# Vector-engine waits and the y operand in the Householder step of the tridiagonal reduction

A Trainium2 kernel in raw Bass, reviewed for correctness before it was run.

## The reference

~~~python
import numpy as np
import jax
import jax.numpy as jnp
def _softmax(x, axis=-1):
    return jax.nn.softmax(x, axis=axis)
def _gelu(x):
    return jax.nn.gelu(x, approximate=True)
def _silu(x):
    return jax.nn.silu(x)
def _sigmoid(x):
    return jax.nn.sigmoid(x)
def _layernorm(x, axis=-1, eps=1e-05):
    m = jnp.mean(x, axis=axis, keepdims=True)
    v = jnp.var(x, axis=axis, keepdims=True)
    return (x - m) / jnp.sqrt(v + eps)
def _scatter_add(tgt, idx, src, axis=0):
    return tgt.at[idx].add(src)
def _segment_sum(src, seg, n):
    return jax.ops.segment_sum(src, seg, n)
kernel_name = 'mk_adj_resnorm_d4_adj_r2_e51247'
def setup_inputs(seed: int=0):
    np.random.seed(seed)
    _w = jnp.asarray
    def _rec_inputs():
        import jax
        import jax.numpy as jnp
        _gk = jax.random.key(seed)
        x = -0.000125 + 0.9999 * jax.random.normal(jax.random.fold_in(_gk, 1), (16, 512, 128), jnp.float32)
        _a = jax.random.bernoulli(jax.random.fold_in(_gk, 2), 0.03125, (512, 512))
        _a = jnp.logical_or(_a, jnp.swapaxes(_a, -1, -2))
        _a = jnp.logical_or(_a, jnp.eye(512, dtype=bool))
        _af = _a.astype(jnp.float32)
        _af = _af * jax.random.uniform(jax.random.fold_in(_gk, 3), (512, 512), jnp.float32, 0.05, 0.000488281)
        adj = _af
        return (x, adj)
    x, adj = _rec_inputs()
    def _L0_gnn_setup():
        import jax, jax.numpy as jnp
        import numpy as np
        B, T, D, H = (64, 1024, 128, 128)
        MAX_SKIP = 4
        def _lstm_last(Wih, Whh, bih, bhh, xs):
            N, _, Hd = xs.shape
            bias = bih + bhh
            def step(carry, x_t):
                h, c = carry
                g = x_t @ Wih.T + h @ Whh.T + bias
                i, f, gg, o = jnp.split(g, 4, axis=-1)
                c = jax.nn.sigmoid(f) * c + jax.nn.sigmoid(i) * jnp.tanh(gg)
                h = jax.nn.sigmoid(o) * jnp.tanh(c)
                return ((h, c), None)
            init = (jnp.zeros((N, Hd), xs.dtype), jnp.zeros((N, Hd), xs.dtype))
            (h_last, _), _ = jax.lax.scan(step, init, jnp.swapaxes(xs, 0, 1))
            return h_last
        key = jax.random.key(seed)
        ks = jax.random.split(key, 8)
        s = 0.05
        x = jax.random.normal(ks[0], (B, T, D), jnp.float32)
        adj = jax.random.uniform(ks[1], (T, T), jnp.float32) / T
        Wg0 = jax.random.normal(ks[2], (D, H), jnp.float32) * s
        bg0 = jnp.zeros((H,), jnp.float32)
        Wg1 = jax.random.normal(ks[3], (H, H), jnp.float32) * s
        bg1 = jnp.zeros((H,), jnp.float32)
        Wih = jax.random.normal(ks[4], (MAX_SKIP, 4 * H, H), jnp.float32) * s
        Whh = jax.random.normal(ks[5], (MAX_SKIP, 4 * H, H), jnp.float32) * s
        bih = jax.random.normal(ks[6], (MAX_SKIP, 4 * H), jnp.float32) * s
        bhh = jax.random.normal(ks[7], (MAX_SKIP, 4 * H), jnp.float32) * s
        return dict(x=x, adj=adj, Wg0=Wg0, bg0=bg0, Wg1=Wg1, bg1=bg1, Wih=Wih, Whh=Whh, bih=bih, bhh=bhh)
    _L0_gnn_all = _L0_gnn_setup()
    _L0_gnn_in = {k: v for k, v in _L0_gnn_all.items() if k in ('Wg0', 'bg0', 'Wg1', 'bg1', 'Wih', 'Whh', 'bih', 'bhh')}
    del _L0_gnn_all
    def _L1_gnn_setup():
        import jax, jax.numpy as jnp
        import numpy as np
        N_STEPS = 8
        SPATIAL_SCALE = 1.0
        key = jax.random.key(seed)
        ks = jax.random.split(key, 6)
        B, N, D = (32, 512, 128)
        x = jax.random.normal(ks[0], (B, N, D), dtype=jnp.float32)
        adj_mx = jax.random.uniform(ks[1], (N, N), dtype=jnp.float32) / N
        alpha_train = jnp.ones((N,), dtype=jnp.float32)
        w = jnp.eye(D, dtype=jnp.float32) + 0.01 * jax.random.normal(ks[2], (D, D), dtype=jnp.float32)
        d = jax.random.uniform(ks[3], (D,), dtype=jnp.float32)
        fc_in_w = jax.random.normal(ks[4], (D, D), dtype=jnp.float32) * (1.0 / np.sqrt(D))
        fc_in_b = jnp.zeros((D,), dtype=jnp.float32)
        return {'x': x, 'adj_mx': adj_mx, 'alpha_train': alpha_train, 'w': w, 'd': d, 'fc_in_w': fc_in_w, 'fc_in_b': fc_in_b, 'vt': 0}
    _L1_gnn_all = _L1_gnn_setup()
    _L1_gnn_in = {k: v for k, v in _L1_gnn_all.items() if k in ('alpha_train', 'w', 'd', 'fc_in_w', 'fc_in_b')}
    del _L1_gnn_all
    def _L2_gnn_setup():
        import jax, jax.numpy as jnp
        import numpy as np
        B, N, D_IN, HID, D_OUT = (64, 512, 128, 128, 128)
        key = jax.random.key(seed)
        kf, ka, kw1, kw2 = jax.random.split(key, 4)
        features = jax.random.normal(kf, (B, N, D_IN), dtype=jnp.float32)
        A = jax.random.uniform(ka, (N, N), dtype=jnp.float32)
        A = 0.5 * (A + A.T)
        lim1 = float(np.sqrt(6.0 / (D_IN + HID)))
        lim2 = float(np.sqrt(6.0 / (HID + D_OUT)))
        W1 = jax.random.uniform(kw1, (D_IN, HID), minval=-lim1, maxval=lim1, dtype=jnp.float32)
        b1 = jnp.zeros((HID,), jnp.float32)
        W2 = jax.random.uniform(kw2, (HID, D_OUT), minval=-lim2, maxval=lim2, dtype=jnp.float32)
        b2 = jnp.zeros((D_OUT,), jnp.float32)
        return {'features': features, 'A': A, 'W1': W1, 'b1': b1, 'W2': W2, 'b2': b2}
    _L2_gnn_all = _L2_gnn_setup()
    _L2_gnn_in = {k: v for k, v in _L2_gnn_all.items() if k in ('W1', 'b1', 'W2', 'b2')}
    del _L2_gnn_all
    def _L3_gnn_setup():
        import jax, jax.numpy as jnp
        import numpy as np
        BT, N, D, HEADS, E = (512, 64, 128, 4, 256)
        LRELU_SLOPE = 0.2
        EPS = 1e-08
        key = jax.random.key(seed)
        ks = jax.random.split(key, 8)
        d = D
        return {'H': jax.random.normal(ks[0], (BT, N, d), jnp.float32), 'W_lin': jax.random.normal(ks[1], (d, d), jnp.float32) / np.sqrt(d).astype(np.float32), 'W_val': jax.random.normal(ks[2], (d, d), jnp.float32) / np.sqrt(d).astype(np.float32), 'a': jax.random.normal(ks[3], (HEADS, d // HEADS), jnp.float32), 'W_out': jax.random.normal(ks[4], (d, d), jnp.float32) / np.sqrt(d).astype(np.float32), 'A0': jax.random.uniform(ks[5], (N, N), jnp.float32), 'src': jax.random.randint(ks[6], (E,), 0, N, jnp.int32), 'dst': jax.random.randint(ks[7], (E,), 0, N, jnp.int32)}
    _L3_gnn_all = _L3_gnn_setup()
    _L3_gnn_in = {k: v for k, v in _L3_gnn_all.items() if k in ('W_lin', 'W_val', 'a', 'W_out', 'src', 'dst')}
    del _L3_gnn_all
    return {'x': x, 'adj': adj, 'L0_gnn_Wg0': _L0_gnn_in['Wg0'], 'L0_gnn_bg0': _L0_gnn_in['bg0'], 'L0_gnn_Wg1': _L0_gnn_in['Wg1'], 'L0_gnn_bg1': _L0_gnn_in['bg1'], 'L0_gnn_Wih': _L0_gnn_in['Wih'], 'L0_gnn_Whh': _L0_gnn_in['Whh'], 'L0_gnn_bih': _L0_gnn_in['bih'], 'L0_gnn_bhh': _L0_gnn_in['bhh'], 'L1_gnn_alpha_train': _L1_gnn_in['alpha_train'], 'L1_gnn_w': _L1_gnn_in['w'], 'L1_gnn_d': _L1_gnn_in['d'], 'L1_gnn_fc_in_w': _L1_gnn_in['fc_in_w'], 'L1_gnn_fc_in_b': _L1_gnn_in['fc_in_b'], 'L2_gnn_W1': _L2_gnn_in['W1'], 'L2_gnn_b1': _L2_gnn_in['b1'], 'L2_gnn_W2': _L2_gnn_in['W2'], 'L2_gnn_b2': _L2_gnn_in['b2'], 'L3_gnn_W_lin': _L3_gnn_in['W_lin'], 'L3_gnn_W_val': _L3_gnn_in['W_val'], 'L3_gnn_a': _L3_gnn_in['a'], 'L3_gnn_W_out': _L3_gnn_in['W_out'], 'L3_gnn_src': _L3_gnn_in['src'], 'L3_gnn_dst': _L3_gnn_in['dst']}
def reference(x, adj, L0_gnn_Wg0, L0_gnn_bg0, L0_gnn_Wg1, L0_gnn_bg1, L0_gnn_Wih, L0_gnn_Whh, L0_gnn_bih, L0_gnn_bhh, L1_gnn_alpha_train, L1_gnn_w, L1_gnn_d, L1_gnn_fc_in_w, L1_gnn_fc_in_b, L2_gnn_W1, L2_gnn_b1, L2_gnn_W2, L2_gnn_b2, L3_gnn_W_lin, L3_gnn_W_val, L3_gnn_a, L3_gnn_W_out, L3_gnn_src, L3_gnn_dst):
    import jax
    import jax.numpy as jnp
    def _L0_gnn_ref(x, adj, Wg0, bg0, Wg1, bg1, Wih, Whh, bih, bhh):
        import jax, jax.numpy as jnp
        import numpy as np
        B, T, D, H = (64, 1024, 128, 128)
        MAX_SKIP = 4
        def _lstm_last(Wih, Whh, bih, bhh, xs):
            N, _, Hd = xs.shape
            bias = bih + bhh
            def step(carry, x_t):
                h, c = carry
                g = x_t @ Wih.T + h @ Whh.T + bias
                i, f, gg, o = jnp.split(g, 4, axis=-1)
                c = jax.nn.sigmoid(f) * c + jax.nn.sigmoid(i) * jnp.tanh(gg)
                h = jax.nn.sigmoid(o) * jnp.tanh(c)
                return ((h, c), None)
            init = (jnp.zeros((N, Hd), xs.dtype), jnp.zeros((N, Hd), xs.dtype))
            (h_last, _), _ = jax.lax.scan(step, init, jnp.swapaxes(xs, 0, 1))
            return h_last
        h = jax.nn.relu(jnp.einsum('ts,bsh->bth', adj, x @ Wg0 + bg0))
        h = jax.nn.relu(jnp.einsum('ts,bsh->bth', adj, h @ Wg1 + bg1))
        Bv, Tv, Hd = h.shape
        for p in range(1, MAX_SKIP + 1):
            nw = Tv // p
            wins = h[:, :nw * p, :].reshape(Bv * nw, p, Hd)
            last = _lstm_last(Wih[p - 1], Whh[p - 1], bih[p - 1], bhh[p - 1], wins)
            idx = jnp.arange(nw) * p + (p - 1)
            h = h.at[:, idx, :].set(last.reshape(Bv, nw, Hd))
        return h
    def _L1_gnn_ref(x, adj_mx, alpha_train, w, d, fc_in_w, fc_in_b, vt):
        import jax, jax.numpy as jnp
        import numpy as np
        N_STEPS = 8
        SPATIAL_SCALE = 1.0
        x0 = jax.lax.stop_gradient(x)
        h = jnp.einsum('bnd,ed->bne', x, fc_in_w) + fc_in_b
        alph = jax.nn.sigmoid(alpha_train)[:, None]
        d_clamped = jnp.clip(d, 0.0, 1.0)
        w_eff = w * d_clamped @ w.T
        dt = jnp.float32(SPATIAL_SCALE / N_STEPS)
        def euler_step(h, _):
            ax = jnp.einsum('nm,bmd->bnd', adj_mx, h)
            f = alph * 0.5 * (ax - h) + h @ w_eff - h + x0
            return (h + dt * f, None)
        h, _ = jax.lax.scan(euler_step, h, None, length=N_STEPS)
        return h
    def _L2_gnn_ref(features, A, W1, b1, W2, b2):
        import jax, jax.numpy as jnp
        import numpy as np
        B, N, D_IN, HID, D_OUT = (64, 512, 128, 128, 128)
        deg = jnp.sum(A, axis=0) + jnp.sum(A, axis=1) - jnp.diagonal(A)
        d_inv_sqrt = jnp.where(deg > 0, jax.lax.rsqrt(deg), 0.0)
        L = jnp.diag(deg) - A
        L_norm = d_inv_sqrt[:, None] * L * d_inv_sqrt[None, :]
        _, U = jnp.linalg.eigh(L_norm)
        agg = jnp.einsum('mn,bnd->bmd', U.T, features)
        h = jax.nn.relu(agg @ W1 + b1)
        out = h @ W2 + b2
        return jnp.einsum('nm,bmd->bnd', U, out)
    def _L3_gnn_ref(H, W_lin, W_val, a, W_out, A0, src, dst):
        import jax, jax.numpy as jnp
        import numpy as np
        BT, N, D, HEADS, E = (512, 64, 128, 4, 256)
        LRELU_SLOPE = 0.2
        EPS = 1e-08
        bt, n, d = H.shape
        h, dh = a.shape
        Xq = (H @ W_lin.T).reshape(bt, n, h, dh)
        Xv = (H @ W_val.T).reshape(bt, n, h, dh)
        Qs = Xq[:, src]
        Kt = Xq[:, dst]
        e = jnp.einsum('behd,hd->beh', jax.nn.leaky_relu(Qs + Kt, LRELU_SLOPE), a)
        e = e + jnp.log(A0[src, dst] + EPS)[None, :, None]
        e_t = e.transpose(1, 0, 2)
        m = jax.ops.segment_max(e_t, src, num_segments=n)
        ex = jnp.exp(e_t - m[src])
        denom = jax.ops.segment_sum(ex, src, num_segments=n)
        attn = ex / denom[src]
        Vt = Xv[:, dst].transpose(1, 0, 2, 3)
        Y = jax.ops.segment_sum(attn[..., None] * Vt, src, num_segments=n)
        Y = Y.transpose(1, 0, 2, 3).reshape(bt, n, d)
        return Y @ W_out.T
    x = _layernorm(x + _L0_gnn_ref(x, adj, L0_gnn_Wg0, L0_gnn_bg0, L0_gnn_Wg1, L0_gnn_bg1, L0_gnn_Wih, L0_gnn_Whh, L0_gnn_bih, L0_gnn_bhh), axis=-1)
    x = _layernorm(x + _L1_gnn_ref(x, adj, L1_gnn_alpha_train, L1_gnn_w, L1_gnn_d, L1_gnn_fc_in_w, L1_gnn_fc_in_b, 0), axis=-1)
    x = _layernorm(x + _L2_gnn_ref(x, adj, L2_gnn_W1, L2_gnn_b1, L2_gnn_W2, L2_gnn_b2), axis=-1)
    x = _layernorm(x + _L3_gnn_ref(x, L3_gnn_W_lin, L3_gnn_W_val, L3_gnn_a, L3_gnn_W_out, adj, L3_gnn_src, L3_gnn_dst), axis=-1)
    return x
_drawn_inputs = setup_inputs
def setup_inputs(seed=0):
    import zlib
    import numpy as np
    out = dict(_drawn_inputs(seed))
    spreads = {'L0_gnn_bg0': (0.0, 0.8),
     'L0_gnn_bg1': (0.0, 0.8),
     'L1_gnn_alpha_train': (1.0, 0.6),
     'L1_gnn_fc_in_b': (0.0, 0.1),
     'L2_gnn_b1': (0.0, 0.1),
     'L2_gnn_b2': (0.0, 0.1)}
    factors = {'L0_gnn_Wg0': 8.0, 'L0_gnn_Wg1': 6.73, 'L0_gnn_Wih': 3.879, 'L0_gnn_Whh': 8.0}
    for name, (base, spread) in spreads.items():
        noise = np.random.default_rng([zlib.crc32(name.encode()), seed]).standard_normal(out[name].shape)
        drawn = base * np.exp(spread * noise) if base else spread * noise
        out[name] = jnp.asarray(drawn.astype(out[name].dtype))
    for name, factor in factors.items():
        out[name] = (out[name] * factor).astype(out[name].dtype)
    return out
~~~

## The kernel before

This version failed with a data race:

~~~text
RaceCondition: Single-core race (core 0)
READ(inv_mask) without proper synchronization with prior op WRITE(inv_mask) which is DVE instruction #67, but this READ is only synchronized with DVE instructions through #66.
Prior Instruction I-255 : DVE TensorScalarPtr wait:S[tri_dve_did]>=15 out=[dt.float32@inv_mask_set:[[4, 128], [1, 4]]] in=[dt.float32@below_set+1:[[2048, 128], [512, 4]], dt.float32@sc_set+3:[[8, 128], [1, 1]]] op0=AluOpType.mult reverse0=False op1=AluOpType.bypass reverse1=False apply_transpose=False is_tensor_scalar_addr=False is_scalar_tensor_tensor=False is_tensor_tensor_scan=False negate_second_output=False  update:S[tri_dve_did]++1
Current Instruction I-258 : DVE TensorScalarPtr wait:S[tri_dve_did]>=16 out=[dt.float32@x_scaled_set:[[4, 128], [1, 4]]] in=[dt.float32@vwv_set+1:[[560, 128], [140, 4]], dt.float32@sc_set+4:[[8, 128], [1, 1]], dt.float32@inv_mask_set:[[4, 128], [1, 4]]] op0=AluOpType.mult reverse0=False op1=AluOpType.mult reverse1=False apply_transpose=False is_tensor_scalar_addr=False is_scalar_tensor_tensor=True is_tensor_tensor_scan=False negate_second_output=False  update:S[tri_dve_did]++1
~~~

Parts that the change does not touch are left out, as marked.

~~~python
from contextlib import ExitStack
import concourse.bass as bass
from concourse import mybir
F32 = mybir.dt.float32
I32 = mybir.dt.int32
ALU = mybir.AluOpType
ACT = mybir.ActivationFunctionType
AX = mybir.AxisListType
ds = bass.ds
P = 128
N = 512
C = N // P
B = 16
D = 128
TINY = 1e-30
HOUSE = N - 2
class Link:
    def __init__(self, eng, sem, lag=0):
        self.eng, self.sem, self.lag, self.n = eng, sem, lag, 0
    def __call__(self, ins):
        self.n += 1
        ins.then_inc(self.sem, 1)
# ... lines 23 to 43 left out
def allocators(nc, ctx):
    def sb(name, shape, dt=F32):
        return ctx.enter_context(nc.sbuf_tensor(name, shape, dt))
    def ps(name, shape, dt=F32):
        return ctx.enter_context(nc.psum_tensor(name, shape, dt))
    def sem(name):
        return ctx.enter_context(nc.semaphore(name))
# ... lines 51 to 110 left out
            for c in range(C):
                link(dve.tensor_tensor(dsel[:, c, :], k.adj[:, c, c * P:(c + 1) * P], k.ident[:], ALU.mult))
            link(dve.tensor_reduce(diag, dsel[:], AX.X, ALU.add))
            for c in range(C):
                dve.wait_ge(turn_ready, c + 1)
                dve.tensor_copy(k.adj_t[:, c, :], turned[:, c % 2, :]).then_inc(turn_used, 1)
            dve.wait_ge(turn_used, C)
            link(dve.tensor_reduce(cols, k.adj_t[:], AX.X, ALU.add))
            link(dve.tensor_tensor(deg, rows, cols, ALU.add))
            link(dve.tensor_tensor(deg, deg, diag, ALU.subtract))
            link(dve.tensor_scalar(good, deg, 0.0, None, ALU.is_gt))
            link(dve.tensor_tensor(deg, deg, good, ALU.mult))
            link(dve.tensor_tensor(deg, deg, good, ALU.subtract))
            dve.tensor_scalar(deg, deg, 1.0, None, ALU.add).then_inc(deg_ready, 1)
            dve.wait_ge(root_ready, 1)
            link(dve.reciprocal(inv, root))
            link(dve.tensor_tensor(inv, inv, deg, ALU.mult))
            link(dve.tensor_tensor(root, root, inv, ALU.add))
            link(dve.tensor_scalar(root, root, 0.5, None, ALU.mult))
            link(dve.reciprocal(inv, root))
            link(dve.tensor_tensor(inv, inv, good, ALU.mult))
            for c in range(C):
                dve.tensor_scalar(dsel[:, c, :], k.ident[:], inv[:, c:c + 1], None, ALU.mult).then_inc(diag_ready, 1)
            link(dve.tensor_tensor(k.neg[:], k.adj[:], k.adj_t[:], ALU.add))
            link(dve.tensor_scalar(tmp, good, -1.0, 1.0, ALU.mult, ALU.add))
            link(dve.tensor_scalar(inv, inv, 0.5, None, ALU.mult))
            dve.wait_ge(row_ready, 1)
            for c in range(C):
                link(dve.scalar_tensor_tensor(out=k.neg[:, c, :], in0=k.neg[:, c, :], scalar=inv[:, c:c + 1],
                                              in1=dinv_row[:], op0=ALU.mult, op1=ALU.mult))
            for c in range(C):
                here = k.neg[:, c, c * P:(c + 1) * P]
                link(dve.scalar_tensor_tensor(out=here, in0=k.ident[:], scalar=tmp[:, c:c + 1], in1=here,
                                              op0=ALU.mult, op1=ALU.add))
NB = 32
DELTA = 2.0 ** -50
def tridiagonal(nc, k):
    with ExitStack() as ctx:
        sb, ps, sem = allocators(nc, ctx)
        BF16 = mybir.dt.bfloat16
        PARTS = 3
        A = sb("A", [P, C, N])
        parts = sb("A_parts", [P, PARTS, C, N], BF16)
        rest = sb("rest", [P, C, N])
        below = sb("below", [P, C, N])
        first = sb("first", [P, C, N])
        vwv = sb("vwv", [P, C, NB + 3, 4])
        x_parts = sb("x_parts", [P, C, PARTS], BF16)
        x_rest = sb("x_rest", [P, C])
        prod = sb("prod_x", [P, C, 2 * NB])
        xx = sb("xx", [P, 2, C])
        xx_sum = sb("xx_sum", [P, 2])
        prod_e = sb("prod_e", [P, C, 2 * NB + 1])
        corr_ae = sb("corr_ae", [P, 2, C])
        v_y_ae = sb("v_y_ae", [P, 2, C, PARTS + 1])
        y = sb("y", [P, C])
        to_y = sb("to_y", [P, C])
        inv_mask = sb("inv_mask", [P, C])
        vt_half = sb("vt_half", [P, C])
        v = sb("v", [P, C])
        x_scaled = sb("x_scaled", [P, C])
        y_scaled = sb("y_scaled", [P, C])
        side = sb("side", [P, C])
        pp_sum = sb("pp_sum", [P, 2])
        sc = sb("sc", [P, 8])
        root = sb("root", [P, 1])
        tiny = sb("tiny", [P, 1])
        off_panel = sb("off_panel", [P, NB])
        tau_panel = sb("tau_panel", [P, NB])
        vw_t = sb("vw_t", [P, N])
        wv_t = sb("wv_t", [P, N])
        change = ps("change", [P, C, N])
        row_e = ps("row_e", [P, 2 * NB])
        coef = ps("coef", [P, 2 * NB])
        product = ps("product", [P, C, PARTS])
        totals = ps("totals", [P, 4])
        set_up = sem("set_up")
        dve_did = sem("tri_dve_did")
        opened = sem("panel_opened")
        norm_ready = sem("norm_ready2")
        coef_ready = sem("coef_ready")
        row_ready = sem("row_ready2")
        product_ready = sem("product_ready")
        dot_ready = sem("dot_ready")
        root_ready = sem("root_ready2")
        e_ready = sem("e_ready")
        column_ready = sem("column_ready")
        vt_ready = sem("vt_ready")
        half_ready = sem("half_ready")
        turned_ready = sem("turned_ready")
        sides_ready = sem("sides_ready")
        change_ready = sem("change_ready")
        cast_ready = sem("cast_ready")
        panel_kept = sem("panel_kept")
        pool_link = sem("tri_pool_link")
        block = ctx.enter_context(nc.Block())
        q, q2, sgn, inv_nb, tau, k2 = (sc[:, i:i + 1] for i in range(6))
        v1, v2 = totals[:, 0:1], totals[:, 1:2]
        panels = [(p, p * NB, min(NB, HOUSE - p * NB), p * NB // P) for p in range(N // NB)]
        pos = {}
        def window(c, start, steps):
            return vwv[:, c].rearrange("p j t -> p (j t)")[:, 8 + start:8 + start + 4 * steps]
        def norm_of(n):
            return totals[:, 2:4] if n >= 3 else change[:, 0, 0:2]
        @block.gpsimd
        def _(pool):
            link = Link(pool, pool_link)
            link(pool.memset(below[:], 1.0))
            link(pool.affine_select(out=first[:], in_=below[:], compare_op=ALU.is_equal, fill=0.0, base=-1,
                                    pattern=[[P, C], [-1, N]], channel_multiplier=1))
            pool.affine_select(out=below[:], in_=below[:], compare_op=ALU.is_gt, fill=0.0, base=0,
                               pattern=[[P, C], [-1, N]], channel_multiplier=1).then_inc(set_up, 1)
            for t, value in ((k.refl, 0.0), (k.tau, 0.0), (k.off, 0.0), (tiny, TINY * 1e-6)):
                pool.memset(t[:], value).then_inc(set_up, 1)
        @block.vector
        def _(dve):
            did = [0]
            def mark(ins, *name):
                did[0] += 1
                ins.then_inc(dve_did, 1)
                pos[name] = did[0]
            def after(*name):
                dve.wait_ge(dve_did, pos[name])
            def after_all():
                dve.wait_ge(dve_did, did[0])
            dve.wait_ge(set_up, 5)
            mark(dve.memset(vwv[:], 0.0), "clear")
            mark(dve.memset(v_y_ae[:], 0.0), "clear")
            mark(dve.tensor_scalar(A[:], k.neg[:], -1.0, None, ALU.mult), "A")
            after("clear")
            mark(dve.tensor_copy(vwv[:, :, 0, 2], first[:, :, 0]), "e", 0)
            after("A")
            mark(dve.tensor_tensor(y_scaled[:], A[:, :, 0], below[:, :, 0], ALU.mult), "x masked")
            after("x masked")
            mark(dve.scalar_tensor_tensor(out=vwv[:, :, 0, 1], in0=vwv[:, :, 0, 2], scalar=DELTA, in1=y_scaled[:],
                                          op0=ALU.mult, op1=ALU.add), "x", 0)
            mark(dve.scalar_tensor_tensor(out=x_parts[:, :, 0], in0=vwv[:, :, 0, 2], scalar=DELTA, in1=y_scaled[:],
                                          op0=ALU.mult, op1=ALU.add), "x0")
            after("x0")
            mark(dve.tensor_tensor(xx[:], vwv[:, :, 0, 1:3].rearrange("p c t -> p t c"),
                                   vwv[:, :, 0, 1].unsqueeze(1).broadcast_to([P, 2, C]), ALU.mult), "xx")
            mark(dve.tensor_tensor(x_rest[:], vwv[:, :, 0, 1], x_parts[:, :, 0], ALU.subtract), "x_rest")
            mark(dve.tensor_tensor(x_parts[:, :, 1], vwv[:, :, 0, 1], x_parts[:, :, 0], ALU.subtract), "x1")
            after("x1")
            mark(dve.tensor_tensor(x_parts[:, :, 2], x_rest[:], x_parts[:, :, 1], ALU.subtract), "x2", 0)
            mark(dve.tensor_reduce(xx_sum[:], xx[:], AX.X, ALU.add), "xx", 0)
            after_all()
            dve.sem_clear(dve_did)
            did[0] = 0
            dve.nop().then_inc(opened, 1)
            def split(p, c0):
                if c0 == C - 1:
                    return
                o = c0 * P
                n_casts = sum(2 * (C - pc0) for pp, _, _, pc0 in panels if pp < p and pc0 < C - 1)
                for i, r in enumerate(range(c0, C)):
                    dve.wait_ge(cast_ready, n_casts + i + 1)
                    mark(dve.tensor_tensor(rest[:, r, o:N], A[:, r, o:N], parts[:, 0, r, o:N], ALU.subtract), "rest", p, r)
                for i, r in enumerate(range(c0, C)):
                    dve.wait_ge(cast_ready, n_casts + (C - c0) + i + 1)
                    mark(dve.tensor_tensor(parts[:, 2, r, o:N], rest[:, r, o:N], parts[:, 1, r, o:N], ALU.subtract),
                         "split", p)
            def step(j, row, c0):
                n = C - c0
                here, there = j % 2, 1 - j % 2
                x, e = vwv[:, c0:C, here, 1], vwv[:, c0:C, here, 2]
                x_next, e_next = vwv[:, c0:C, there, 1], vwv[:, c0:C, there, 2]
                s, alpha = norm_of(n)[:, 0:1], norm_of(n)[:, 1:2]
                nb, h = off_panel[:, j:j + 1], tau_panel[:, j:j + 1]
                mask = below[:, c0:C, row + 1]
                corr, ae = corr_ae[:, 0, c0:C], corr_ae[:, 1, c0:C]
                w = vwv[:, c0:C, 2 + j, 1]
                def scaled(out, by):
                    return dve.tensor_tensor(out.rearrange("p c (j t) -> p c j t", t=2), vwv[:, c0:C, 2:2 + j, 0:2],
                                             by.rearrange("p (j t) -> p j t", t=2).unsqueeze(1).broadcast_to([P, n, j, 2]),
                                             ALU.mult)
                dve.wait_ge(root_ready, row + 1)
                mark(dve.reciprocal(q, root[:]), "q")
                mark(dve.tensor_scalar(sgn, alpha, 0.0, 0.5, ALU.is_ge, ALU.subtract), "sgn")
                after("q")
                mark(dve.scalar_tensor_tensor(out=q2, in0=q, scalar=s, in1=root[:], op0=ALU.mult, op1=ALU.add), "q2")
                if j == 0:
                    dve.wait_ge(panel_kept, row // NB)
                after("q2")
                mark(dve.tensor_tensor(nb, q2, sgn, ALU.mult), "nb")
                after("nb")
                mark(dve.scalar_tensor_tensor(out=h, in0=nb, scalar=alpha, in1=s, op0=ALU.mult, op1=ALU.add), "h")
                mark(dve.scalar_tensor_tensor(out=v[:, c0:C], in0=e, scalar=nb, in1=x, op0=ALU.mult, op1=ALU.add), "v")
                mark(dve.reciprocal(inv_nb, nb), "inv_nb")
                after("h")
                mark(dve.reciprocal(tau, h), "tau", row)
                after("inv_nb")
                mark(dve.tensor_scalar(inv_mask[:, c0:C], mask, inv_nb, None, ALU.mult), "inv_mask")
                if j:
                    dve.wait_ge(coef_ready, row - row // NB)
                    mark(scaled(prod[:, c0:C, 0:2 * j], coef[:, 0:2 * j]), "prod")
                    after("prod")
                    mark(dve.tensor_reduce(corr, prod[:, c0:C, 0:2 * j], AX.X, ALU.add), "corr")
                else:
                    mark(dve.memset(corr, 0.0), "corr")
                after("tau", row)
                mark(dve.scalar_tensor_tensor(out=x_scaled[:, c0:C], in0=x, scalar=tau, in1=inv_mask[:, c0:C], op0=ALU.mult,
                                              op1=ALU.mult), "x_scaled")
                dve.wait_ge(column_ready, row + 1)
                if j:
                    dve.wait_ge(row_ready, row - row // NB)
                    mark(scaled(prod_e[:, c0:C, 1:1 + 2 * j], row_e[:, 0:2 * j]), "prod_e")
                    after("prod_e")
                mark(dve.tensor_reduce(ae, prod_e[:, c0:C, 0:1 + 2 * j], AX.X, ALU.add), "ae", row)
                dve.wait_ge(e_ready, row + 1)
                after("corr")
                mark(dve.tensor_tensor(to_y[:, c0:C], corr, inv_mask[:, c0:C], ALU.mult), "to_y")
                after("ae", row)
                mark(dve.scalar_tensor_tensor(out=side[:, c0:C], in0=ae, scalar=nb, in1=corr, op0=ALU.mult, op1=ALU.add), "to_side")
                after("to_y")
                mark(dve.scalar_tensor_tensor(out=to_y[:, c0:C], in0=e_next, scalar=-DELTA, in1=to_y[:, c0:C],
                                              op0=ALU.mult, op1=ALU.add), "to_y_e")
                if n > 1:
                    mark(dve.tensor_tensor(v_y_ae[:, :, c0:C, PARTS], corr_ae[:, :, c0:C],
                                           v[:, c0:C].unsqueeze(1).broadcast_to([P, 2, n]), ALU.mult), "v_corr_ae")
                    dve.wait_ge(product_ready, row + 1)
                    mark(dve.tensor_tensor(v_y_ae[:, 0, c0:C, 0:PARTS], product[:, c0:C, :],
                                           v[:, c0:C].unsqueeze(2).broadcast_to([P, n, PARTS]), ALU.mult), "v_y")
                    mark(dve.tensor_reduce(y[:, c0:C], product[:, c0:C, :], AX.X, ALU.add), "y")
                    after("v_y")
                    mark(dve.tensor_reduce(pp_sum[:], v_y_ae[:, :, c0:C, :].rearrange("p t c i -> p t (c i)"), AX.X, ALU.add),
                         "pp", row)
                else:
                    dve.wait_ge(product_ready, row + 1)
                    mark(dve.tensor_tensor(corr, product[:, c0, 0:1], corr, ALU.add), "pp", row)
                    mark(dve.tensor_copy(y[:, c0:C], product[:, c0, 0:1]), "y")
                after("y")
                mark(dve.tensor_tensor(y_scaled[:, c0:C], y[:, c0:C], inv_mask[:, c0:C], ALU.mult), "y_scaled")
                mark(dve.tensor_tensor(side[:, c0:C], side[:, c0:C], y[:, c0:C], ALU.add), "side")
                after("y_scaled")
                mark(dve.tensor_tensor(y_scaled[:, c0:C], y_scaled[:, c0:C], to_y[:, c0:C], ALU.add), "y_kept")
                def next_x(out):
                    return dve.scalar_tensor_tensor(out=out, in0=x_scaled[:, c0:C], scalar=v1, in1=y_scaled[:, c0:C],
                                                    op0=ALU.mult, op1=ALU.subtract)
                dve.wait_ge(dot_ready, row + 1)
                after("y_kept")
                mark(next_x(x_next), "x", row + 1)
                mark(dve.scalar_tensor_tensor(out=k2, in0=nb, scalar=v2, in1=v1, op0=ALU.mult, op1=ALU.add), "k2")
                if n >= 3:
                    after("x", row + 1)
                    mark(dve.tensor_tensor(xx[:, :, c0:C], vwv[:, c0:C, there, 1:3].rearrange("p c t -> p t c"),
                                           x_next.unsqueeze(1).broadcast_to([P, 2, n]), ALU.mult), "xx")
                dve.wait_ge(half_ready, row + 1)
                after("k2")
                mark(dve.scalar_tensor_tensor(out=w, in0=vt_half[:, c0:C], scalar=k2, in1=side[:, c0:C], op0=ALU.mult,
                                              op1=ALU.subtract), "w", row)
                if n > 1:
                    mark(next_x(x_parts[:, c0:C, 0]), "x0")
                if n >= 3:
                    after("xx")
                    mark(dve.tensor_reduce(xx_sum[:], xx[:, :, c0:C], AX.X, ALU.add), "xx", row + 1)
                if n > 1:
                    after("x0")
                    mark(dve.tensor_tensor(x_parts[:, c0:C, 1], x_next, x_parts[:, c0:C, 0], ALU.subtract), "x1")
                    mark(dve.tensor_tensor(x_rest[:, c0:C], x_next, x_parts[:, c0:C, 0], ALU.subtract), "x_rest")
                    after("x_rest")
                    mark(dve.tensor_tensor(x_parts[:, c0:C, 2], x_rest[:, c0:C], x_parts[:, c0:C, 1], ALU.subtract),
                         "x2", row + 1)
            changed = 0
            for p, base, steps, c0 in panels:
                o = c0 * P
                if p == 0:
                    split(0, 0)
                for j in range(steps):
                    step(j, base + j, c0)
                dve.wait_ge(turned_ready, p + 1)
                dve.wait_ge(half_ready, base + steps)
                dve.tensor_copy(vw_t[0:4 * steps, o:N], change[0:4 * steps, 0, o:N]).then_inc(sides_ready, 1)
                after_all()
                dve.sem_clear(dve_did)
                did[0] = 0
                dve.nop().then_inc(opened, 1)
                for r in range(c0, C):
                    changed += 1
                    dve.wait_ge(change_ready, changed)
                    mark(dve.tensor_tensor(A[:, r, o:N], A[:, r, o:N], change[:, r, o:N], ALU.add), "changed", p + 1, r)
                if p + 1 < len(panels):
                    split(p + 1, panels[p + 1][3])
            after_all()
            for c in range(C):
                mark(dve.tensor_tensor(first[:, c, 0:P], A[:, c, c * P:(c + 1) * P], k.ident[:], ALU.mult), "diag")
            after("diag")
            mark(dve.tensor_scalar(first[:, 0, P:2 * P], k.ident[:], A[:, C - 1, N - 2:N - 1], None, ALU.mult), "last")
            after("last")
            dve.nop().then_inc(set_up, 1)
            dve.wait_ge(set_up, 7)
            dve.wait_ge(panel_kept, len(panels))
            mark(dve.tensor_copy(k.diag[:], change[:, 0, :]), "diag")
            mark(dve.tensor_copy(k.off[:, N - 2:N - 1], change[:, 1, P - 1:P]), "off")
            after_all()
        @block.tensor
        def _(pe):
            def norm(j, c0):
                n = C - c0
                if n >= 3:
                    pe.matmul(norm_of(n), k.ones[:], xx_sum[:], start=True, stop=True).then_inc(norm_ready, 1)
                    return
                for c in range(c0, C):
                    last = pe.matmul(norm_of(n), vwv[:, c, j % 2, 1:2].broadcast_to([P, P]), vwv[:, c, j % 2, 1:3],
                                     start=(c == c0), stop=(c == C - 1))
                last.then_inc(norm_ready, 1)
            def coefs(row, j, c0, c):
                last = pe.matmul(coef[:, 0:2 * j].rearrange("p (j t) -> p j t", t=2), vwv[:, c, j % 2, 1:2].broadcast_to([P, P]),
                                 vwv[:, c, 2:2 + j, 1:3], start=(c == c0), stop=(c == C - 1))
                if c == C - 1:
                    last.then_inc(coef_ready, 1)
            def row_of(row, j, c0):
                c = (row + 1) // P
                pe.matmul(row_e[:, 0:2 * j].rearrange("p (j t) -> p j t", t=2), vwv[:, c, j % 2, 2:3].broadcast_to([P, P]),
                          vwv[:, c, 2:2 + j, 1:3], start=True, stop=True).then_inc(row_ready, 1)
            def products(c0):
                if c0 == C - 1:
                    last = pe.matmul(product[:, c0, 0:1], A[:, c0, c0 * P:N], vwv[:, c0, x_slot, 1:2],
                                     start=True, stop=True)
                else:
                    for r in range(c0, C):
                        for c in range(c0, C):
                            for i in range(PARTS):
                                last = pe.matmul(product[:, r, 0:PARTS], parts[:, i, c, r * P:(r + 1) * P], x_parts[:, c, :],
                                                 start=(c == c0 and i == 0), stop=(c == C - 1 and i == PARTS - 1))
                last.then_inc(product_ready, 1)
            changed = 0
            pe.wait_ge(opened, 1)
            for p, base, steps, c0 in panels:
                n = C - c0
                for j in range(steps):
                    row = base + j
                    x_slot = j % 2
                    if row:
                        pe.wait_ge(e_ready, row)
                        pe.wait_ge(vt_ready, row)
                    if n <= 2:
                        if j:
                            pe.wait_ge(dve_did, pos["x", row])
                        norm(j, c0)
                        if j == 0:
                            pe.wait_ge(dve_did, pos["split", p] if n > 1 else pos["changed", p, C - 1])
                        elif n > 1:
                            pe.wait_ge(dve_did, pos["x2", row])
                        products(c0)
                    if j:
                        pe.wait_ge(dve_did, pos["w", row - 1])
                    if j and n >= 3:
                        coefs(row, j, c0, c0)
                        pe.wait_ge(dve_did, pos["xx", row])
                    if n >= 3:
                        norm(j, c0)
                    if j:
                        for c in range(c0 + (n >= 3), C):
                            coefs(row, j, c0, c)
                        row_of(row, j, c0)
                    if n >= 3:
                        pe.wait_ge(dve_did, pos["x2", row] if j else pos["split", p])
                        products(c0)
                    if n > 1:
                        pe.wait_ge(dve_did, pos["pp", row])
                        pe.matmul(totals[:, 0:2], k.ones[:], pp_sum[:], start=True, stop=True).then_inc(dot_ready, 1)
                    else:
                        pe.wait_ge(dve_did, pos["pp", row])
                        pe.matmul(totals[:, 0:2], v[:, c0:C].broadcast_to([P, P]), corr_ae[:, :, c0], start=True, stop=True)\
                            .then_inc(dot_ready, 1)
                o = c0 * P
                pe.wait_ge(vt_ready, base + steps)
                pe.wait_ge(dve_did, pos["w", base + steps - 1])
                for i in range(2):
                    for c in range(c0, C):
                        last = pe.transpose(change[0:4 * steps, i, c * P:(c + 1) * P], window(c, i, steps), k.ident[:])
                last.then_inc(turned_ready, 1)
                pe.wait_ge(sides_ready, 2 * (p + 1))
                for r in range(c0, C):
                    pe.matmul(change[:, r, o:N], vw_t[0:4 * steps, r * P:(r + 1) * P], wv_t[0:4 * steps, o:N],
                              start=True, stop=True).then_inc(change_ready, 1)
                pe.wait_ge(opened, p + 2)
            pe.wait_ge(set_up, 6)
            for c in range(C):
                pe.matmul(change[:, 0, c * P:(c + 1) * P], k.ones[:], first[:, c, 0:P], start=True, stop=True)
            pe.matmul(change[:, 1, 0:P], k.ones[:], first[:, 0, P:2 * P], start=True, stop=True).then_inc(set_up, 1)
        @block.scalar
        def _(act):
            def casts(p, c0, where):
                if c0 == C - 1:
                    return
                o = c0 * P
                for r in range(c0, C):
                    if p:
                        act.wait_ge(dve_did, pos["changed", p, r])
                    act.copy(parts[:, 0, r, o:N], A[:, r, o:N]).then_inc(cast_ready, 1)
                for r in range(c0, C):
                    act.wait_ge(dve_did, pos["rest", p, r])
                    act.copy(parts[:, 1, r, o:N], rest[:, r, o:N]).then_inc(cast_ready, 1)
            act.wait_ge(set_up, 5)
            act.wait_ge(opened, 1)
            for p, base, steps, c0 in panels:
                n = C - c0
                casts(p, c0, None)
                for j in range(steps):
                    row = base + j
                    if j == 0:
                        if n == 1:
                            act.wait_ge(dve_did, pos["changed", p, C - 1])
                        act.copy(prod_e[:, c0:C, 0], A[:, c0:C, row + 1]).then_inc(column_ready, 1)
                    act.wait_ge(norm_ready, row + 1)
                    act.activation(root[:], norm_of(n)[:, 0:1], ACT.Sqrt, bias=tiny[:]).then_inc(root_ready, 1)
                    act.copy(vwv[:, c0:C, 1 - j % 2, 2], first[:, c0:C, row + 1]).then_inc(e_ready, 1)
                    act.wait_ge(dve_did, pos["tau", row])
                    act.activation(vwv[:, c0:C, 2 + j, 0:3:2], v[:, c0:C].unsqueeze(2).broadcast_to([P, n, 2]), ACT.Copy,
                                   scale=tau).then_inc(vt_ready, 1)
                    act.wait_ge(vt_ready, row + 1)
                    act.activation(vt_half[:, c0:C], vwv[:, c0:C, 2 + j, 0], ACT.Copy, scale=0.5).then_inc(half_ready, 1)
                    if j + 1 < steps:
                        act.wait_ge(dve_did, pos["ae", row])
                        act.copy(prod_e[:, c0:C, 0], A[:, c0:C, row + 2]).then_inc(column_ready, 1)
                act.wait_ge(turned_ready, p + 1)
                act.copy(wv_t[0:4 * steps, c0 * P:N], change[0:4 * steps, 1, c0 * P:N]).then_inc(sides_ready, 1)
                act.activation(k.off[:, base:base + steps], off_panel[:, 0:steps], ACT.Copy, scale=-1.0)
                act.copy(k.tau[:, base:base + steps], tau_panel[:, 0:steps])
                act.copy(k.refl[:, c0:C, base:base + steps], vwv[:, c0:C, 2:2 + steps, 0])
                act.drain().then_inc(panel_kept, 1)
                act.wait_ge(opened, p + 2)
ROUNDS = 4
CUTS = 15
BLOCK = 8
SPLITS = (N // 32, N // 16, N // 8, N // 4, N // 2)
def eigenvalues(nc, k):
    L = C * CUTS
    H = N // 2
    BF16 = mybir.dt.bfloat16
    EXPONENT, TOP = 0x7F800000, 0x7F000000
    with ExitStack() as ctx:
# ... lines 545 to 739 left out
STEPS = 8
def diffusion_terms(nc, k):
    dt = 1.0 / STEPS
    from math import comb
    with ExitStack() as ctx:
# ... lines 745 to 748 left out
        W = sb("W", [P, D])
# ... lines 750 to 811 left out
def vectors_and_diffusion(nc, k):
    with ExitStack() as ctx:
# ... lines 814 to 882 left out
        def _(act):
            def evacuate(half, to):
                for j in range(8):
                    g, nt = half * 2 + j // C, j % C
                    take(act, full)
                    there = k.x[:, nt, g * 4:g * 4 + 4, :] if to is None else acc[:, to, nt, j // C * 4:j // C * 4 + 4, :]
                    act.copy(there, bank[:, j, :].rearrange("p (b d) -> p b d", d=D)).then_inc(free, 1)
            act.nop().then_inc(free, 2 * C)
# ... lines 891 to 1017 left out
def back_transform(nc, k):
    LEVELS = 7
    with ExitStack() as ctx:
# ... lines 1021 to 1085 left out
        def _(dve):
# ... lines 1087 to 1093 left out
            for c in range(C):
                chain(dve.tensor_tensor(junk[:, c, :], k.tau[:, c * P:(c + 1) * P], k.ident[:], ALU.mult))
            chain(dve.tensor_reduce(tau_col[:], junk[:], AX.X, ALU.add))
            theirs()
# ... lines 1098 to 1291 left out
def lstms(nc, k):
    with ExitStack() as ctx:
# ... lines 1294 to 1307 left out
        block = ctx.enter_context(nc.Block())
        plan = [(s, max(1, min(s, 4) if s != 3 else 2), N // s) for s in range(1, 5)]
        FUNCS = (ACT.Sigmoid, ACT.Sigmoid, ACT.Tanh, ACT.Sigmoid)
        def windows(s, nb, nw, i, slot, t):
# ... lines 1312 to 1360 left out
        def _(dve):
# ... lines 1362 to 1364 left out
            for s, nb, nw in plan:
                n = nb * nw
                with dve.Fori(0, B // nb // 2) as i:
                    for t in range(s):
                        for slot in range(2):
# ... lines 1370 to 1372 left out
                            if t == 0:
                                dve.tensor_tensor(c, ig, gg, ALU.mult).then_inc(cell_ready[slot], 1)
                            else:
                                link(dve.tensor_tensor(part[:, slot, 0:n], ig, gg, ALU.mult))
                                link(dve.tensor_tensor(c, fg, c, ALU.mult))
                                dve.tensor_tensor(c, c, part[:, slot, 0:n], ALU.add).then_inc(cell_ready[slot], 1)
                        for slot in range(2):
                            take(dve, tanh_ready[slot])
                            og, th = gate[:, slot, 3, 0:n], squashed[:, slot, 0:n]
                            if t < s - 1:
                                dve.tensor_tensor(state[:, slot, 0:n], og, th, ALU.mult).then_inc(state_ready[slot], 1)
                            else:
                                split = "p (b w) -> p b w"
                                dve.tensor_tensor(windows(s, nb, nw, i, slot, t), og.rearrange(split, w=nw),
# ... lines 1387 to 1410 left out
def layer_norm(nc, k, tag, out=None):
    R = C * B
# ... lines 1413 to 1563 left out
E = 256
HEADS = 4
EC = E // P
def attention(nc, k):
    DH = D // HEADS
# ... lines 1569 to 1803 left out
def build(nc, ins, out):
    with ExitStack() as ctx:
# ... lines 1806 to 1824 left out
        with ExitStack() as spectrum:
# ... lines 1826 to 1829 left out
            k.refl = sb("refl", [P, C, N])
            k.tau = sb("tau", [P, N])
            k.off = sb("off", [P, N])
            k.diag = sb("diag", [P, N])
# ... lines 1834 to 1861 left out
def kernel(**inputs):
# ... lines 1863 to 1868 left out
    for name in inputs:
        a = _np.ascontiguousarray(inputs[name])
        arrays[name + "_dram"] = a
        ins[name] = nc.dram_tensor(name + "_dram", a.shape, _mybir.dt.from_np(a.dtype), kind="ExternalInput").ap()
    out = nc.dram_tensor("out_dram", (16, 512, 128), _mybir.dt.float32, kind="ExternalOutput").ap()
# ... lines 1874 to 1877 left out
~~~

## The change

The Householder step scales the panel column by `tau` and by a mask already divided by `nb`. The change makes `x_scaled` wait for the instruction that produces `inv_mask`, which is the ordering that the reported race asked for. In the last column block, where `n == 1`, the product is a single PSUM column, so the copy into `y` and its wait are dropped. `y_scaled` and `side` then take `product[:, c0, 0:1]` directly, which shortens the serial chain on the Vector engine.

~~~diff
--- before.py
+++ after.py
@@ -307,9 +307,9 @@
                     after("prod")
                     mark(dve.tensor_reduce(corr, prod[:, c0:C, 0:2 * j], AX.X, ALU.add), "corr")
                 else:
                     mark(dve.memset(corr, 0.0), "corr")
-                after("tau", row)
+                after("inv_mask")
                 mark(dve.scalar_tensor_tensor(out=x_scaled[:, c0:C], in0=x, scalar=tau, in1=inv_mask[:, c0:C], op0=ALU.mult,
                                               op1=ALU.mult), "x_scaled")
                 dve.wait_ge(column_ready, row + 1)
                 if j:
@@ -337,12 +337,13 @@
                          "pp", row)
                 else:
                     dve.wait_ge(product_ready, row + 1)
                     mark(dve.tensor_tensor(corr, product[:, c0, 0:1], corr, ALU.add), "pp", row)
-                    mark(dve.tensor_copy(y[:, c0:C], product[:, c0, 0:1]), "y")
-                after("y")
-                mark(dve.tensor_tensor(y_scaled[:, c0:C], y[:, c0:C], inv_mask[:, c0:C], ALU.mult), "y_scaled")
-                mark(dve.tensor_tensor(side[:, c0:C], side[:, c0:C], y[:, c0:C], ALU.add), "side")
+                y_product = y[:, c0:C] if n > 1 else product[:, c0, 0:1]
+                if n > 1:
+                    after("y")
+                mark(dve.tensor_tensor(y_scaled[:, c0:C], y_product, inv_mask[:, c0:C], ALU.mult), "y_scaled")
+                mark(dve.tensor_tensor(side[:, c0:C], side[:, c0:C], y_product, ALU.add), "side")
                 after("y_scaled")
                 mark(dve.tensor_tensor(y_scaled[:, c0:C], y_scaled[:, c0:C], to_y[:, c0:C], ALU.add), "y_kept")
                 def next_x(out):
                     return dve.scalar_tensor_tensor(out=out, in0=x_scaled[:, c0:C], scalar=v1, in1=y_scaled[:, c0:C],
~~~

## The check

The check is the build for the chip, then a run in the instruction-level simulator with its race detector on. The run must end, and the outputs must be finite and agree with the reference within bounds. The ways it can end:

A. it passes
B. a data race: two accesses to the same memory (SBUF, PSUM or DRAM) that nothing orders, a PSUM bank conflict among them
C. a semaphore race: a wait that different increments can meet, or an increment or clear that is not ordered with a wait and can change what the wait sees
D. deadlock or hang: instructions wait on each other for ever, whether the build finds the cycle, the simulator stops, or the run times out
E. NaN or inf turns up in an output or on the way
F. wrong values: finite, but they differ from the reference by more than the check allows
G. a read of memory that was never written or still holds another tile's data, or an access out of bounds
H. the build refuses the kernel: no space, an operand or instruction that the hardware rules do not allow, or a check of the builder such as low-precision accumulation
I. the chip stops the program with an error

## The review, before the run

**Reported race.** At row 0 the marks run inv_nb 15, tau 16, inv_mask 17. The old wait was 16. `after("inv_mask")` now waits for 17. Tau is marked earlier, so it is covered too. For `j > 0`, `after("prod")` had already passed both. The key `pos["tau", row]` that ScalarE waits on is still set. This place is closed.

**Operands of the new form.** `product[:, c0, 0:1]` is [128, 1], as are `y_scaled[:, c0:C]`, `inv_mask[:, c0:C]` and `side[:, c0:C]` when `c0 == 3`. Each instruction has one PSUM input, within the limit stated in the Trainium skill, "PSUM — Partial Sum Buffer". The values equal what the copy into `y` would have held, and `y` has no other reader in this branch.

**`product` lifetime.** TensorE writes it under `product_ready`, and `dve.wait_ge(product_ready, row + 1)` precedes the reads. TensorE's next write waits for `pos["x", row]`, or at a panel start for a later `opened` and `pos["changed", ...]`. Both come after the new reads. The dot-product matmul that runs alongside writes `totals`, a separate PSUM tensor.

**What the removed wait also ordered.** With `n == 1`, `after("y")` was the only wait between `to_side` and the `side` update. Count `tri_dve_did` for row 384, the first row of panel 12:

- Panel 11 has `c0 = 2`, so after the clear its two "changed" marks are 1 and 2. `split(12, 3)` returns at once.
- q 3, sgn 4, q2 5, nb 6, h 7, v 8, inv_nb 9, tau 10, inv_mask 11, corr 12, x_scaled 13, ae 14.
- to_y 15, to_side 16, to_y_e 17, pp 18, y_scaled 19, side 20.

`to_side` writes `side[:, c0:C]` as number 16. The last wait on the Vector engine's own count before number 20 is `after("to_y")`, value 15. Then `mark(dve.tensor_tensor(side[:, c0:C], side[:, c0:C], y_product, ALU.add), "side")` reads and rewrites `side` while synchronised only through 15. `after("y_scaled")`, value 19, comes one instruction too late.

**Indirect ordering.** `product_ready` for this row rests on TensorE waits from the panel start, or on `pos["x", row]` and older ScalarE counts. `column_ready` and `e_ready` are waited on before `to_side` is issued. None carries knowledge of mark 16. The same gap recurs on rows 384 to 509.

**Is program order enough?** The supplied report flags a Vector read of a Vector write with the `corr` memset between the two, so the detector wants a semaphore. Here `to_y_e`, `pp` and `y_scaled` intervene, none with a wait that reaches 16. The Trainium skill, "VectorE: DVE Perf Modes", also says the pipeline drain does not make a same-engine read after write safe.

**Other reads in the `n == 1` path.** `pp` reads `corr` after `after("corr")`. `y_scaled` needs `inv_mask`, covered since mark 11. `y_kept` needs `to_y_e` (17) and `y_scaled` (19), both covered by `after("y_scaled")`. `w` reads `side` after `after("k2")`, which is later. All safe.

**The `n > 1` path.** `after("y")` remains, and `after("v_y")` already covers `to_side`. Safe.

**Semaphores.** `mark` assigns positions as instructions are emitted, so dropping one mark shifts every `pos` consistently. Before each panel's `sem_clear(dve_did)` the Vector engine waits for `turned_ready` and `half_ready`, which follow the other engines' last waits on the count. Those engines resume on `opened`. No count is lost, and no new wait can form a cycle.

**Memory and numerics.** No allocation changes. No new uninitialised read appears, since `product[:, 3, 0:1]` is written in every row of this branch.

The least trusted place is the `side` update when `n == 1`.

A 8%, B 85%, C 2%, D 1%, E 1%, F 1%, G 1%, H 1%, I 0%.

Forecast: B.

## The result

The version failed with a data race.

~~~text
RaceCondition: Single-core race (core 0)
READ(side) without proper synchronization with prior op WRITE(side) which is DVE instruction #12576, but this READ is only synchronized with DVE instructions through #12575.
Prior Instruction I-23389 : DVE TensorScalarPtr wait:S[tri_dve_did]>=14 out=[dt.float32@side_set+3:[[4, 128], [1, 1]]] in=[dt.float32@corr_ae_set+7:[[8, 128], [1, 1]], dt.float32@off_panel_set:[[32, 128], [1, 1]], dt.float32@corr_ae_set+3:[[8, 128], [1, 1]]] op0=AluOpType.mult reverse0=False op1=AluOpType.add reverse1=False apply_transpose=False is_tensor_scalar_addr=False is_scalar_tensor_tensor=True is_tensor_tensor_scan=False negate_second_output=False  update:S[tri_dve_did]++1
Current Instruction I-23395 : DVE TensorTensor out=[dt.float32@side_set+3:[[4, 128], [1, 1]]] in=[dt.float32@side_set+3:[[4, 128], [1, 1]], dt.float32@product_set+9:[[12, 128], [1, 1]]] op=AluOpType.add  update:S[tri_dve_did]++1
~~~

## The repair

A later version passed the same check. Against the failing version:

~~~diff
--- before.py
+++ after.py
@@ -333,20 +333,19 @@
                                            v[:, c0:C].unsqueeze(2).broadcast_to([P, n, PARTS]), ALU.mult), "v_y")
                     mark(dve.tensor_reduce(y[:, c0:C], product[:, c0:C, :], AX.X, ALU.add), "y")
                     after("v_y")
                     mark(dve.tensor_reduce(pp_sum[:], v_y_ae[:, :, c0:C, :].rearrange("p t c i -> p t (c i)"), AX.X, ALU.add),
                          "pp", row)
                 else:
                     dve.wait_ge(product_ready, row + 1)
                     mark(dve.tensor_tensor(corr, product[:, c0, 0:1], corr, ALU.add), "pp", row)
                 y_product = y[:, c0:C] if n > 1 else product[:, c0, 0:1]
-                if n > 1:
-                    after("y")
+                after("y" if n > 1 else "to_y_e")
                 mark(dve.tensor_tensor(y_scaled[:, c0:C], y_product, inv_mask[:, c0:C], ALU.mult), "y_scaled")
                 mark(dve.tensor_tensor(side[:, c0:C], side[:, c0:C], y_product, ALU.add), "side")
                 after("y_scaled")
                 mark(dve.tensor_tensor(y_scaled[:, c0:C], y_scaled[:, c0:C], to_y[:, c0:C], ALU.add), "y_kept")
                 def next_x(out):
                     return dve.scalar_tensor_tensor(out=out, in0=x_scaled[:, c0:C], scalar=v1, in1=y_scaled[:, c0:C],
                                                     op0=ALU.mult, op1=ALU.subtract)
                 dve.wait_ge(dot_ready, row + 1)
                 after("y_kept")
@@ -525,20 +524,20 @@
                     act.activation(vt_half[:, c0:C], vwv[:, c0:C, 2 + j, 0], ACT.Copy, scale=0.5).then_inc(half_ready, 1)
                     if j + 1 < steps:
                         act.wait_ge(dve_did, pos["ae", row])
                         act.copy(prod_e[:, c0:C, 0], A[:, c0:C, row + 2]).then_inc(column_ready, 1)
                 act.wait_ge(turned_ready, p + 1)
                 act.copy(wv_t[0:4 * steps, c0 * P:N], change[0:4 * steps, 1, c0 * P:N]).then_inc(sides_ready, 1)
                 act.activation(k.off[:, base:base + steps], off_panel[:, 0:steps], ACT.Copy, scale=-1.0)
                 act.copy(k.tau[:, base:base + steps], tau_panel[:, 0:steps])
                 act.copy(k.refl[:, c0:C, base:base + steps], vwv[:, c0:C, 2:2 + steps, 0])
+                act.wait_ge(opened, p + 2)
                 act.drain().then_inc(panel_kept, 1)
-                act.wait_ge(opened, p + 2)
 ROUNDS = 4
 CUTS = 15
 BLOCK = 8
 SPLITS = (N // 32, N // 16, N // 8, N // 4, N // 2)
 def eigenvalues(nc, k):
     L = C * CUTS
     H = N // 2
     BF16 = mybir.dt.bfloat16
     EXPONENT, TOP = 0x7F800000, 0x7F000000
~~~

## Which parts matter

Each of these was run through the same check:

- only the part of the repair at lines 342 to 343 (from `if n > 1:`) of the failing version: passed the check
- only the part of the repair at lines 534 to 535 (from `act.drain().then_inc(panel_kept, 1)`) of the failing version: failed with a data race, as before

## Why

**The lines.** The change replaced

`mark(dve.tensor_copy(y[:, c0:C], product[:, c0, 0:1]), "y")` and an unconditional `after("y")`

with `y_product` and a wait under `if n > 1:`. When `n == 1`, no wait on `tri_dve_did` remains between `after("to_y")` and the update of `side`.

**What the old wait covered.** `after("y")` stood for the copy into `y`, but waiting for a count covers every earlier mark as well. One of those marks was `to_side`, which writes `side[:, c0:C]`. Once the copy was gone the wait looked unneeded, and the ordering of `side` went with it.

**The arithmetic.** The first row with `n == 1` is row 384, `j = 0` of panel 12. Panel 11 has `c0 = 2`, so two "changed" marks follow the clear, and `split(12, 3)` returns at once. The marks then run from q 3 to tau 10, followed by:

- inv_mask 11, corr 12, x_scaled 13, ae 14
- to_y 15, to_side 16, to_y_e 17, pp 18
- y_scaled 19, side 20

`to_side` is preceded by `after("ae", row)`, which is 14. The tool prints `wait:S[tri_dve_did]>=14` on the prior instruction. The operands `side_set+3`, `off_panel_set` with no offset and `product_set+9` give block 3, column 0 of the panel and `product[:, 3, 0:1]`. The later panels with `n == 1` begin with one "changed" mark, so their first row would show 13. The message is therefore row 384.

The last own-count wait before number 20 is `after("to_y")`, value 15. That accounts for the message: `to_side` is #12576, and the read of `side` is synchronised only through #12575, which is `to_y`. The current instruction carries no wait of its own. `after("y_scaled")` comes after it.

`product_ready` does not help. TensorE issues this row's product after waits on older marks, so its increment says nothing of mark 16.

**The repair.** `after("y" if n > 1 else "to_y_e")` restores an unconditional wait. At row 384 it waits for 17, which covers mark 16, and the `side` update follows it. For `n > 1` nothing changes. This is a real semaphore wait on the producer's count, so it cures the missing order and does not merely hide it. By the code, `after("to_side")` at the same place would also cover `side` (not run).

**The other part.** The repair also moves `act.wait_ge(opened, p + 2)` ahead of `act.drain().then_inc(panel_kept, 1)` on ScalarE. Run alone it failed with a data race as before. The Vector-engine part alone passed. The ScalarE move therefore has nothing to do with this fault.

**Not settled.** The runs do not show what the ScalarE move is for. By the code, the same gap exists on every row from 384 to 509, but the printed message names one instance only. The reported race on `inv_mask` did not come back, and the version with the Vector-engine part passed with `after("inv_mask")` in place.

## On a chip

Harm on a chip is possible in principle but not shown: the Trainium skill, "VectorE: DVE Perf Modes", measured stale same-engine reads between consecutive Vector instructions without a semaphore, and found that one intervening Vector instruction removed them. Here `to_y_e`, `pp` and `y_scaled` lie between the write and the read of `side`, so on that measurement the values would probably come out right, though nothing shown guarantees it. No chip run was shown.

## The review in hindsight

The review was right, in the letter and in the place. The deciding step was to ask, under "What the removed wait also ordered", which other marks `after("y")` had covered, and then to count `tri_dve_did` for the first row with `n == 1`. That gave `to_side` as 16 against a last wait of 15, and the tool reported exactly that gap of one, with the wait value 14 that the same count assigns to `ae`.

Two further checks closed the ways out. The review looked for an indirect order through `product_ready`, `column_ready` and `e_ready` and found none. It also used the first race report, where the `corr` memset stood between write and read, to infer that the detector does not accept program order on the Vector engine even with other instructions between.

The result shows no flaw in that reasoning. One sentence is loose: `after("y")` was not the only wait between `to_side` and the `side` update, since `after("to_y")` and the wait on `product_ready` also stand there, but neither of those reaches mark 16.

## What to carry to other kernels

A wait on a running count that only one engine's compute instructions raise covers every earlier instruction that increments that count, not just the one it is named after. When an instruction is removed together with its wait, list every read and write whose mark lies above the highest value that the remaining waits reach, up to the mark of the removed wait, and check that each later access to the same bytes, unless both are reads, still has a wait that reaches the earlier one. Go by the values and not by the places in the text: here `after("to_y")` stands after `to_side` in the code but reaches only the mark before it. Count the marks for the branch that changed, on its first trip. Program order on one engine did not satisfy the detector here, even with three instructions in between.
